# A change to a kernel

A Trainium2 kernel in Tile. Each change is traced through the code before it is run; then its result is given, and at the end why.

## The inputs

From the reference program:

~~~python
kernel_name = 'mk_adj_preln_d4_adj_256_7b1ac9'
~~~

The reference program's inputs, by name, type and shape:

~~~text
x: float32 [128, 128, 256]
adj: float32 [128, 128]
L0_gnn_edge_bias: float32 [128, 256]
L0_gnn_gate_weight: float32 [256, 1]
L0_gnn_bias_gate: float32 [128, 1]
L0_gnn_out_edge_bias: float32 [128, 256]
L0_gnn_out_gate_weight: float32 [256, 1]
L0_gnn_out_bias_gate: float32 [128, 1]
L0_gnn_loop_gate: float32 [256, 1]
L1_gnn_Wqkv: float32 [256, 768]
L1_gnn_Wo: float32 [256, 256]
L2_gnn_W1: float32 [256, 512]
L2_gnn_W2: float32 [512, 1024]
L2_gnn_W3: float32 [1024, 256]
L3_gnn_W1: float32 [512, 256]
L3_gnn_b1: float32 [512]
L3_gnn_g1: float32 [512]
L3_gnn_be1: float32 [512]
L3_gnn_W2: float32 [256, 512]
L3_gnn_b2: float32 [256]
L3_gnn_g2: float32 [256]
L3_gnn_be2: float32 [256]
~~~

## The kernel

This version passes the check below.

~~~python
from contextlib import ExitStack
import concourse.bass as bass
import concourse.tile as tile
from concourse import mybir
from concourse.masks import make_identity
from concourse._compat import with_exitstack
FP = mybir.dt.float32
AF = mybir.ActivationFunctionType
ALU = mybir.AluOpType
AX = mybir.AxisListType
PSUM = bass.MemoryType.PSUM
DRAM = bass.MemoryType.DRAM
P = 128
LN_EPS = 1e-5
BN_EPS = 1e-5
NEG = -1e30
@with_exitstack
def kernel_body(
    ctx: ExitStack,
    tc: tile.TileContext,
    x: bass.AP,
    adj: bass.AP,
    edge_bias: bass.AP,
    gate_weight: bass.AP,
    bias_gate: bass.AP,
    out_edge_bias: bass.AP,
    out_gate_weight: bass.AP,
    out_bias_gate: bass.AP,
    loop_gate: bass.AP,
    Wqkv: bass.AP,
    Wo: bass.AP,
    W1: bass.AP,
    W2: bass.AP,
    W3: bass.AP,
    bW1: bass.AP,
    b1: bass.AP,
    g1: bass.AP,
    be1: bass.AP,
    bW2: bass.AP,
    b2: bass.AP,
    g2: bass.AP,
    be2: bass.AP,
    out: bass.AP,
):
    nc = tc.nc
    B, N, D = x.shape
    G = 4
    NG = B // G
    T = G * N
    DC = D // P
    H1 = W1.shape[1]
    HC1 = H1 // P
    H2 = W2.shape[1]
    HC2 = H2 // P
    F1 = bW1.shape[0]
    FC = F1 // P
    assert N == P and T == 512 and D == 256 and H1 == 512 and B % G == 0
    const = ctx.enter_context(tc.tile_pool(name="const", bufs=1))
    scratch = ctx.enter_context(tc.tile_pool(name="scratch", bufs=1, space=DRAM))
    psum = ctx.enter_context(tc.tile_pool(name="psum", bufs=8, space=PSUM))
    def bank(shape, name):
        return psum.tile(shape, FP, tag="bank", name=name)
    def rows(w):
        return w.rearrange("(c p) f -> p c f", p=P)
    ident = const.tile([P, P], FP, name="ident")
    make_identity(nc, ident)
    adj_sb = const.tile([P, P], FP, name="adj_sb")
    nc.sync.dma_start(adj_sb, adj)
    zs = ExitStack()
    zp = zs.enter_context(tc.tile_pool(name="zp", bufs=2, side="right"))
    ZT = {}
    passA = ExitStack()
    weights = passA.enter_context(tc.tile_pool(name="weights", bufs=1))
    xin = passA.enter_context(tc.tile_pool(name="xin", bufs=4))
    X = {}
    def load_x(g):
        X[g] = xin.tile([P, G, D], FP, tag="x", name=f"x_{g}")
        nc.sync.dma_start(X[g], x[g * G : (g + 1) * G].rearrange("b n d -> n b d"))
    load_x(0)
    w1 = weights.tile([P, DC, H1], FP, name="w1")
    w2 = weights.tile([P, HC1, H2], FP, name="w2")
    w3 = weights.tile([P, HC2, D], FP, name="w3")
    eb = weights.tile([P, D], FP, name="eb")
    oeb = weights.tile([P, D], FP, name="oeb")
    gw = weights.tile([P, 3, D], FP, name="gw")
    gb = const.tile([P, 3], FP, name="gb")
    nhalf = const.tile([P, 8], FP, name="nhalf")
    adjT = const.tile([P, P], FP, name="adjT")
    ain = const.tile([P, P], FP, name="ain")
    aout = const.tile([P, P], FP, name="aout")
    maskb = const.tile([P, P], FP, name="maskb")
    a2T = const.tile([P, P], FP, name="a2T")
    ahT = const.tile([P, P], FP, name="ahT")
    m_qk = weights.tile([P, DC, D], FP, name="m_qk")
    w_vo = weights.tile([P, DC, D], FP, name="w_vo")
    bw1T = weights.tile([P, DC, F1], FP, name="bw1T")
    NV = 3 * FC + 3 * DC
    vecs = const.tile([P, NV], FP, name="vecs")
    stats1 = const.tile([P, FC, NG, 6], FP, name="stats1")
    stats2 = const.tile([P, DC, NG, 6], FP, name="stats2")
    nc.gpsimd.memset(nhalf, -0.5)
    nc.gpsimd.memset(gb, 0.0)
    for i, v in enumerate((gate_weight, out_gate_weight, loop_gate)):
        nc.scalar.dma_start(
            gw[:, i, :], bass.AP(tensor=v.tensor, offset=v.offset, ap=[[0, P], [1, D]])
        )
    nc.scalar.dma_start(gb[:, 0:1], bias_gate)
    nc.scalar.dma_start(gb[:, 1:2], out_bias_gate)
    w = passA.enter_context(tc.tile_pool(name="work", bufs=2))
    small = passA.enter_context(tc.tile_pool(name="small", bufs=4))
    wide1 = w.tile([P, HC2 * T], FP, tag="h2T", name="wide1", bufs=1)
    wide2 = w.tile([P, 3 * HC2 * T // 4], FP, tag="h2s", name="wide2", bufs=1)
    taken = {}
    def part_of(tile_, *shape):
        n = 1
        for k in shape:
            n *= k
        at = taken.get(id(tile_), 0)
        taken[id(tile_)] = at + n
        flat = tile_[:, at : at + n]
        return flat.rearrange("p (a b) -> p a b", a=shape[0]) if len(shape) == 2 else flat
    wqkv, wT = part_of(wide2, DC, 3 * D), part_of(wide2, 3 * DC, D)
    wo = part_of(wide1, DC, D)
    bw1, bw2, bw2t = part_of(wide1, FC, D), part_of(wide1, DC, F1), part_of(wide1, FC, D)
    an, anT, dscr, f = (part_of(wide1, P) for _ in range(4))
    pos = dscr
    vrow = small.tile([NV, P], FP, name="vrow", bufs=1)
    deg = small.tile([P, 4], FP, name="deg", bufs=1)
    dinv = small.tile([P, 1], FP, name="dinv", bufs=1)
    nc.sync.dma_start(wqkv, rows(Wqkv))
    nc.sync.dma_start(wo, rows(Wo))
    nc.sync.dma_start(eb, edge_bias)
    nc.sync.dma_start(oeb, out_edge_bias)
    load_x(1)
    nc.sync.dma_start(w1, rows(W1))
    nc.sync.dma_start(w2, rows(W2))
    load_x(2)
    nc.sync.dma_start(w3, rows(W3))
    nc.sync.dma_start(bw1, rows(bW1))
    nc.sync.dma_start(bw2, rows(bW2))
    at = 0
    for v in (b1, g1, be1, b2, g2, be2):
        k = v.shape[0] // P
        nc.sync.dma_start(vrow[at : at + k, :], v.rearrange("(c p) -> c p", p=P))
        at += k
    def inv_sqrt(dst, src, eps):
        if eps:
            nc.vector.tensor_scalar(dst, src, eps, None, ALU.add)
            src = dst
        nc.gpsimd.tensor_tensor(dst, src, nhalf[:, : dst.shape[1]], ALU.pow)
    BW2T = scratch.tile([P, FC, D], FP, name="BW2T")
    def turned(dst, src, nr, name):
        ncol = src.shape[-1] // P
        for c in range(ncol):
            pt = bank([P, nr, P], f"{name}_{c}")
            for r in range(nr):
                nc.tensor.transpose(pt[:, r, :], src[:, r, c * P : (c + 1) * P], ident)
            nc.scalar.copy(dst[:, c, :].rearrange("p (r q) -> p r q", r=nr), pt)
    pa = bank([P, P], "pa")
    nc.tensor.transpose(pa, adj_sb, ident)
    nc.vector.tensor_copy(adjT, pa)
    for dst, src in ((ain, adj_sb), (aout, adjT)):
        nc.vector.tensor_scalar(pos, src, 0.0, None, ALU.is_gt)
        nc.vector.scalar_tensor_tensor(f, src, 0.0, pos, ALU.min, ALU.add)
        nc.vector.tensor_tensor(dst, f, adj_sb, ALU.mult)
    SETS = {}
    def prepare():
        turned(wT, wqkv, DC, "wqkvT")
        for dst, l0, right, name in (
            (m_qk, 0, wT[:, DC : 2 * DC, :], "pqk"),
            (w_vo, 2 * DC, wo, "pvo"),
        ):
            for i in range(DC):
                pw = bank([P, D], f"{name}_{i}")
                for j in range(DC):
                    nc.tensor.matmul(
                        pw, wT[:, l0 + j, i * P : (i + 1) * P], right[:, j, :],
                        start=(j == 0), stop=(j == DC - 1),
                    )
                nc.scalar.copy(dst[:, i, :], pw)
        yield
        nc.gpsimd.affine_select(
            out=maskb, in_=adj_sb, compare_op=ALU.is_ge, fill=NEG, base=0,
            pattern=[[-1, P]], channel_multiplier=1,
        )
        SETS["q"], SETS["v"] = seven_of(m_qk, "m_qk"), seven_of(w_vo, "w_vo")
        yield
        nc.vector.tensor_tensor(a2T, adjT, adjT, ALU.mult)
        SETS["1"] = seven_of(w1, "w1")
        yield
        SETS["2"] = seven_of(w2, "w2")
        SETS["3"] = seven_of(w3, "w3")
        yield
        turned(bw1T, bw1, FC, "bw1T")
        turned(bw2t, bw2, DC, "bw2T")
        nc.sync.dma_start(BW2T, bw2t)
        yield
        nc.vector.tensor_tensor(an, adj_sb, ident, ALU.add)
        nc.vector.tensor_tensor(anT, adjT, ident, ALU.add)
        nc.vector.tensor_reduce(deg[:, 0:1], anT, AX.X, ALU.add)
        nc.vector.tensor_reduce(deg[:, 1:2], an, AX.X, ALU.add)
        nc.vector.scalar_tensor_tensor(
            dscr, an, 1.0, ident, ALU.mult, ALU.mult, accum_out=deg[:, 2:3]
        )
        nc.vector.tensor_tensor(deg[:, 3:4], deg[:, 0:1], deg[:, 1:2], ALU.add)
        nc.vector.tensor_tensor(deg[:, 3:4], deg[:, 3:4], deg[:, 2:3], ALU.subtract)
        inv_sqrt(dinv, deg[:, 3:4], 0.0)
        nc.vector.tensor_scalar(an, an, dinv, None, ALU.mult)
        ph = bank([P, P], "ph")
        nc.tensor.transpose(ph, an, ident)
        nc.vector.tensor_scalar(ahT, ph, dinv, None, ALU.mult)
        pv = bank([P, NV], "pv")
        nc.tensor.transpose(pv, vrow, ident[:NV, :NV])
        nc.vector.tensor_copy(vecs, pv)
        yield
        SETS["b"] = seven_of(bw1T, "bw1T")
    o1 = 3 * FC
    b1_c, g1_c, be1_c = (vecs[:, i * FC : (i + 1) * FC] for i in range(3))
    b2_c, g2_c, be2_c = (vecs[:, o1 + i * DC : o1 + (i + 1) * DC] for i in range(3))
    LAST = NG - 1
    Z = [scratch.tile([P, FC, T], FP, name=f"z_{g}") for g in range(NG)]
    X3 = [scratch.tile([P, G, D], FP, name=f"x3_{g}") for g in range(NG)]
    def norm(g, layer):
        xt = X[g]
        st = small.tile([P, G, 6], FP, tag="st", name=f"st{layer}_{g}")
        mv = small.tile([P, G, 2], FP, tag="mv", name=f"mv{layer}_{g}")
        for b in range(G):
            nc.vector.bn_stats(st[:, b, :], xt[:, b, :])
        for b in range(G):
            nc.vector.bn_aggr(mv[:, b, :], st[:, b, :])
        rs = small.tile([P, G], FP, tag="rs", name=f"rs{layer}_{g}")
        inv_sqrt(rs, mv[:, :, 1], LN_EPS)
        sh = small.tile([P, G], FP, tag="sh", name=f"sh{layer}_{g}")
        nc.vector.scalar_tensor_tensor(sh, mv[:, :, 0], -1.0, rs, ALU.mult, ALU.mult)
        h = w.tile([P, G, D], FP, tag="h", name=f"h{layer}_{g}", bufs=3)
        for b in range(G):
            nc.scalar.activation(
                h[:, b, :], xt[:, b, :], AF.Relu, bias=sh[:, b : b + 1], scale=rs[:, b : b + 1]
            )
        return h
    def mixed(dst, src, aT, name):
        for c in range(src.shape[-1] // P):
            pm = bank([P, G, P], f"{name}_{c}")
            for b in range(G):
                nc.tensor.matmul(
                    pm[:, b, :], src[:, b, c * P : (c + 1) * P], aT, start=True, stop=True
                )
            nc.vector.tensor_copy(dst[:, c, :], pm.rearrange("p b n -> p (b n)"))
    def quarters(a):
        k, t = a.shape[1] // 2, a.shape[2] // 2
        return a[:, :k, :t], a[:, k:, :t], a[:, :k, t:], a[:, k:, t:]
    def seven_of(b, name):
        b11, b21, b12, b22 = quarters(b)
        extra = weights.tile([P, 3, b.shape[1] // 2, b.shape[2] // 2], FP, name=f"{name}_s")
        t1, t2, t4n = (extra[:, i] for i in range(3))
        nc.gpsimd.tensor_tensor(t1, b12, b11, ALU.subtract)
        nc.gpsimd.tensor_tensor(t2, b22, t1, ALU.subtract)
        nc.gpsimd.tensor_tensor(t4n, b21, t2, ALU.subtract)
        nc.gpsimd.tensor_tensor(b12, b22, b12, ALU.subtract)
        return b11, b21, b22, t4n, t1, t2, b12
    def sums(engine, a, extra, s3=None):
        a11, a12, a21, a22 = a
        s3 = a21 if s3 is None else s3
        s1, s2, s4 = (extra[:, i] for i in range(3))
        engine.tensor_tensor(s1, a21, a22, ALU.add)
        engine.tensor_tensor(s2, s1, a11, ALU.subtract)
        engine.tensor_tensor(s4, a12, s2, ALU.subtract)
        engine.tensor_tensor(s3, a11, a21, ALU.subtract)
        return a11, a12, s4, a22, s1, s2, s3
    def quarters_t(aT):
        return quarters(aT)
    def rows_by_half(a_r, b_r, wide):
        def product(r, pb, first):
            nk = a_r[r].shape[1]
            for rr in range(2):
                for c in range(nk):
                    nc.tensor.matmul(
                        pb[:, rr, :], a_r[r][:, c, rr * P : (rr + 1) * P], b_r[r][:, c, :wide],
                        start=(first and rr == 0 and c == 0), stop=(c == nk - 1),
                        skip_group_check=True,
                    )
        return product
    def columns_by_half(a_r, b_r, j0):
        def product(r, pb, first):
            nk = a_r[r].shape[1]
            for jj in range(2):
                at = (j0 + jj) * P
                for c in range(nk):
                    nc.tensor.matmul(
                        pb[:, jj, :], b_r[r][:, c, at : at + P], a_r[r][:, c, :],
                        start=(first and jj == 0 and c == 0), stop=(c == nk - 1),
                        skip_group_check=True,
                    )
        return product
    def seven(product, put, shape, name):
        def kept(pb, i):
            t = w.tile(shape, FP, tag="kept", name=f"{name}_t{i}", bufs=6)
            nc.scalar.copy(t, pb)
            return t
        px = bank(shape, f"{name}_x")
        product(0, px, True)
        t1 = kept(px, 1)
        yield
        py = bank(shape, f"{name}_y")
        product(1, py, True)
        put((0, 0), py, t1)
        yield
        pz = bank(shape, f"{name}_z")
        product(4, pz, True)
        t5 = kept(pz, 5)
        yield
        product(5, px, False)
        t2 = kept(px, 2)
        yield
        product(2, pz, False)
        put((0, 1), pz, t2)
        yield
        product(6, px, False)
        put((1, 1), px, t5)
        yield
        product(3, px, False)
        put((1, 0), px, None)
        yield
    def layer0(g):
        xt = X[g]
        h = norm(g, 0)
        yield
        gl = small.tile([P, G, 3], FP, tag="gl", name=f"gl_{g}")
        gs = w.tile([P, D], FP, tag="gs", name=f"gs_{g}", bufs=1)
        for b in range(G):
            for i in range(3):
                nc.vector.scalar_tensor_tensor(
                    gs, h[:, b, :], 1.0, gw[:, i, :], ALU.mult, ALU.mult,
                    accum_out=gl[:, b, i : i + 1],
                )
            if b == 1:
                yield
        nc.vector.tensor_tensor(gl, gl, gb[:, None, :].to_broadcast([P, G, 3]), ALU.add)
        gt = small.tile([P, G, 3], FP, tag="gt", name=f"gt_{g}")
        nc.scalar.activation(gt, gl, AF.Sigmoid)
        yield
        um = w.tile([P, 2, G, D], FP, tag="um", name=f"m_{g}", bufs=1)
        bias = um[:, 0]
        cmb, cmbT = (
            um[:, 1, 2 * k : 2 * k + 2, :].rearrange("p a (b n) -> p (a b) n", n=P) for k in range(2)
        )
        for b in range(G):
            nc.scalar.activation(bias[:, b, :], eb, AF.Copy, scale=gt[:, b, 0:1])
            nc.scalar.activation(cmb[:, b, :], ain, AF.Copy, scale=gt[:, b, 0:1])
            nc.vector.scalar_tensor_tensor(
                cmb[:, b, :], aout, gt[:, b, 1:2], cmb[:, b, :], ALU.mult, ALU.add
            )
            nc.vector.scalar_tensor_tensor(
                cmb[:, b, :], ident, gt[:, b, 2:3], cmb[:, b, :], ALU.mult, ALU.add
            )
        yield
        for b in range(G):
            nc.vector.scalar_tensor_tensor(
                bias[:, b, :], oeb, gt[:, b, 1:2], bias[:, b, :], ALU.mult, ALU.add
            )
        pc = bank([P, G, P], f"pc_{g}")
        for b in range(G):
            nc.tensor.transpose(pc[:, b, :], cmb[:, b, :], ident)
        nc.vector.tensor_copy(cmbT, pc)
        yield
        for q in range(G // 2):
            pm = bank([P, 2, D], f"pm_{g}_{q}")
            for r in range(2):
                b = 2 * q + r
                nc.tensor.matmul(pm[:, r, :], cmbT[:, b, :], h[:, b, :], start=True, stop=True)
            half = slice(2 * q, 2 * q + 2)
            nc.vector.tensor_tensor(bias[:, half, :], pm, bias[:, half, :], ALU.add)
        yield
        nc.vector.scalar_tensor_tensor(xt, bias, 0.0, xt, ALU.max, ALU.add)
        yield
    def layer1(g):
        xt = X[g]
        h = norm(g, 1)
        yield
        hT = w.tile([P, DC, T], FP, tag="dT", name=f"hT_{g}", bufs=2)
        for c in range(DC):
            pt = bank([P, G, P], f"pt_{g}_{c}")
            for b in range(G):
                nc.tensor.transpose(pt[:, b, :], h[:, b, c * P : (c + 1) * P], ident)
            nc.scalar.copy(hT[:, c, :], pt.rearrange("p b n -> p (b n)"))
        ex = w.tile([P, 4, 1, T // 2], FP, tag="ex", name=f"hs_{g}", bufs=2)
        hs = sums(nc.vector, quarters_t(hT), ex, ex[:, 3])
        yield
        qv = w.tile([P, 2, DC, 2, D], FP, tag="qv", name=f"qv_{g}", bufs=1)
        def product(r, pb, first):
            nc.tensor.matmul(
                pb[:, 0, :], SETS["q"][r][:, 0, :], hs[r][:, 0, :],
                start=first, stop=True, skip_group_check=True,
            )
            for rr in range(2):
                nc.tensor.matmul(
                    pb[:, 1, rr * P : (rr + 1) * P], hs[r][:, 0, rr * P : (rr + 1) * P],
                    SETS["v"][r][:, 0, :], start=False, stop=True, skip_group_check=True,
                )
        def put(ij, pb, other):
            dst = qv[:, ij[0], ij[1]]
            if other is None:
                nc.scalar.copy(dst, pb)
            else:
                nc.vector.tensor_tensor(dst, pb, other, ALU.add)
        yield from seven(product, put, [P, 2, D], f"pqv_{g}")
        def v_of(b):
            return qv[:, b // 2, :, 1, (b % 2) * P : (b % 2 + 1) * P]
        ps = bank([P, G, P], f"ps_{g}")
        for b in range(G):
            for c in range(DC):
                nc.tensor.matmul(
                    ps[:, b, :], qv[:, b // 2, c, 0, (b % 2) * P : (b % 2 + 1) * P],
                    hT[:, c, b * P : (b + 1) * P],
                    start=(c == 0), stop=(c == DC - 1),
                )
        p = w.tile([P, G, P], FP, tag="p", name=f"p_{g}", bufs=1)
        nc.vector.scalar_tensor_tensor(
            p, ps, 1.0 / D**0.5, maskb[:, None, :].to_broadcast([P, G, P]), ALU.mult, ALU.add
        )
        nmax = small.tile([P, G], FP, tag="nmax", name=f"nmax_{g}")
        nc.vector.tensor_reduce(nmax, p, AX.X, ALU.max, negate=True)
        psumr = small.tile([P, G], FP, tag="psumr", name=f"psumr_{g}")
        for b in range(G):
            nc.scalar.activation(
                p[:, b, :], p[:, b, :], AF.Exp, bias=nmax[:, b : b + 1],
                accum_out=psumr[:, b : b + 1],
            )
        rsum = small.tile([P, G], FP, tag="rsum", name=f"rsum_{g}")
        nc.vector.reciprocal(rsum, psumr)
        yield
        pp = bank([P, G, P], f"pp_{g}")
        for b in range(G):
            nc.tensor.transpose(pp[:, b, :], p[:, b, :], ident)
        pT = w.tile([P, G, P], FP, tag="pT", name=f"pT_{g}", bufs=1)
        nc.vector.tensor_copy(pT, pp)
        yield
        for q in range(G // 2):
            py = bank([P, 2, D], f"py_{g}_{q}")
            for r in range(2):
                b = 2 * q + r
                nc.tensor.matmul(py[:, r, :], pT[:, b, :], v_of(b), start=True, stop=True)
            for r in range(2):
                b = 2 * q + r
                nc.vector.scalar_tensor_tensor(
                    xt[:, b, :], py[:, r, :], rsum[:, b : b + 1], xt[:, b, :], ALU.mult, ALU.add
                )
        yield
        h = norm(g, 2)
        yield
        mT = w.tile([P, DC, T], FP, tag="dT", name=f"mT_{g}", bufs=2)
        mixed(mT, h, a2T, f"pm2_{g}")
        ex = w.tile([P, 3, 1, T // 2], FP, tag="ex", name=f"ms_{g}", bufs=2)
        ms = sums(nc.vector, quarters_t(mT), ex)
        yield
        u = w.tile([P, G, H1], FP, tag="um", name=f"u_{g}", bufs=1)
        def put(ij, pb, other):
            i, j = ij
            dst = u[:, 2 * i : 2 * i + 2, j * H1 // 2 : (j + 1) * H1 // 2]
            if other is None:
                nc.scalar.activation(dst, pb, AF.Relu)
            else:
                nc.vector.tensor_tensor(dst, pb, other, ALU.add)
                nc.scalar.activation(dst, dst, AF.Relu)
        yield from seven(
            rows_by_half(ms, SETS["1"], H1 // 2), put, [P, 2, H1 // 2], f"pu_{g}"
        )
        uT = w.tile([P, HC1, T], FP, tag="uT", name=f"uT_{g}", bufs=1)
        mixed(uT, u, a2T, f"pmu_{g}")
        ex = w.tile([P, 3, HC1 // 2, T // 2], FP, tag="us", name=f"us_{g}", bufs=1)
        US[g] = sums(nc.vector, quarters_t(uT), ex)
        yield
    def layer2(g):
        xt, us = X[g], US[g]
        h2T = w.tile([P, HC2, T], FP, tag="h2T", name=f"h2T_{g}", bufs=1)
        a11, a12, a21, a22 = quarters_t(h2T)
        ex = w.tile([P, 3, HC2 // 2, T // 2], FP, tag="h2s", name=f"h2s_{g}", bufs=1)
        h2s = (a11, a12, ex[:, 2], a22, ex[:, 0], ex[:, 1], a21)
        def wide(q):
            def put(ij, pb, other):
                i, j = ij
                j = j * HC2 // 2 + 2 * q
                dst = h2T[:, j : j + 2, i * T // 2 : (i + 1) * T // 2]
                if other is None:
                    nc.scalar.activation(dst, pb, AF.Relu)
                    mine = slice(2 * q, 2 * q + 2)
                    sums(
                        nc.vector if q else nc.gpsimd,
                        [a[:, mine] for a in (a11, a12, a21, a22)], ex[:, :, mine],
                    )
                else:
                    nc.vector.tensor_tensor(dst, pb, other, ALU.add)
                    nc.scalar.activation(dst, dst, AF.Relu)
            return seven(
                columns_by_half(us, SETS["2"], 2 * q), put, [P, 2, T // 2], f"p2_{g}_{q}"
            )
        s = w.tile([P, G, D], FP, tag="qv", name=f"s_{g}", bufs=1)
        def put_s(ij, pb, other):
            i, j = ij
            dst = s[:, 2 * i : 2 * i + 2, j * P : (j + 1) * P]
            if other is None:
                nc.scalar.copy(dst, pb)
            else:
                nc.vector.tensor_tensor(dst, pb, other, ALU.add)
        yield from wide(0)
        late = wide(1)
        for _ in range(6):
            yield next(late)
        third = seven(rows_by_half(h2s, SETS["3"], P), put_s, [P, 2, P], f"p3_{g}")
        yield next(third)
        yield from late
        yield from third
        for q in range(G // 2):
            pr = bank([P, 2, D], f"pr_{g}_{q}")
            nc.tensor.matmul(pr, a2T, s[:, 2 * q : 2 * q + 2, :], start=True, stop=True)
            nc.vector.tensor_tensor(
                xt[:, 2 * q : 2 * q + 2, :], pr, xt[:, 2 * q : 2 * q + 2, :], ALU.add
            )
        nc.gpsimd.dma_start(X3[g], xt)
        yield
    def layer3(g):
        h = norm(g, 3)
        yield
        gT = w.tile([P, DC, T], FP, tag="dT", name=f"gT_{g}", bufs=2)
        mixed(gT, h, ahT, f"pg_{g}")
        ex = w.tile([P, 3, 1, T // 2], FP, tag="ex", name=f"gs_{g}", bufs=2)
        gs = sums(nc.gpsimd, quarters_t(gT), ex)
        yield
        z = ZT[g] = [zp.tile([P, 2, T], FP, tag="z", name=f"zo_{g}_{j}") for j in range(2)]
        done = []
        def put(ij, pb, other):
            i, j = ij
            dst = z[j][:, :, i * T // 2 : (i + 1) * T // 2]
            if other is None:
                nc.scalar.copy(dst, pb)
            else:
                nc.vector.tensor_tensor(dst, pb, other, ALU.add)
            done.append(j)
            if done.count(j) == 2:
                for jj in range(2):
                    nc.vector.bn_stats(stats1[:, 2 * j + jj, g, :], z[j][:, jj, :])
                if g != LAST:
                    nc.sync.dma_start(Z[g][:, 2 * j : 2 * j + 2, :], z[j])
        yield from seven(columns_by_half(gs, SETS["b"], 0), put, [P, 2, T // 2], f"pz_{g}")
    TURN = "CCBCABBCDABCBBCABDDCBADCDDBDCDCBACBBCACACCCbBCBBCBCBBCBCBCBd"
    US = {}
    AHEAD = 3
    def part(f, g):
        return f(g) if 0 <= g < NG else iter(())
    FILL = "apaapaaaaBBABBBBBBBpBABBBApBABBpABBpABBABB"
    stream = {"a": layer0(0), "p": prepare(), "B": layer1(0), "A": part(layer0, 1)}
    for k in FILL:
        next(stream[k])
    assert all(next(stream[k], k) == k for k in "aAB")
    bs, ds = part(layer1, 1), stream["p"]
    next(bs)
    for g in range(NG):
        if g + AHEAD < NG:
            load_x(g + AHEAD)
        stream = {
            "A": part(layer0, g + 2), "B": bs, "C": layer2(g), "D": ds,
            "b": part(layer1, g + 2), "d": layer3(g),
        }
        for k in TURN:
            next(stream[k], None)
        assert all(next(stream[k], k) == k for k in "ABCD")
        bs, ds = stream["b"], stream["d"]
    for _ in ds:
        pass
    passA.close()
    def bn_affine(stats, nch, gam, bet, name, bias=None):
        mv = const.tile([P, nch, 2], FP, name=f"mv_{name}")
        for j in range(nch):
            nc.vector.bn_aggr(mv[:, j, :], stats[:, j].rearrange("p g s -> p (g s)"))
        mean = mv[:, :, 0]
        if bias is not None:
            mean = const.tile([P, nch], FP, name=f"mean_{name}")
            nc.vector.tensor_tensor(mean, mv[:, :, 0], bias, ALU.add)
        sc = const.tile([P, nch], FP, name=f"sc_{name}")
        inv_sqrt(sc, mv[:, :, 1], BN_EPS)
        nc.vector.tensor_tensor(sc, sc, gam, ALU.mult)
        sh = const.tile([P, nch], FP, name=f"sh_{name}")
        nc.vector.tensor_tensor(sh, mean, sc, ALU.mult)
        nc.vector.tensor_tensor(sh, bet, sh, ALU.subtract)
        if bias is not None:
            part = const.tile([P, nch], FP, name=f"part_{name}")
            nc.vector.tensor_tensor(part, bias, sc, ALU.mult)
            nc.vector.tensor_tensor(sh, sh, part, ALU.add)
        return sc, sh
    keep = ctx.enter_context(tc.tile_pool(name="keep", bufs=1, reuse_waits="tile"))
    O = [keep.tile([P, DC, T], FP, name=f"o_{g}") for g in range(NG)]
    EARLY = 6
    x3p = ctx.enter_context(tc.tile_pool(name="x3p", bufs=EARLY, reuse_waits="tile"))
    zin = zs.enter_context(
        tc.tile_pool(name="zin", bufs=3, side="right", reuse_waits="tile")
    )
    bw2T = keep.tile([P, FC, D], FP, name="bw2T")
    nc.scalar.dma_start(bw2T, BW2T)
    ORDER = [LAST, *range(LAST)]
    AT_ONCE = 3
    R = {}
    def load_z(n):
        z = zin.tile([P, FC, T], FP, tag="zi", name=f"zi_{ORDER[n]}")
        nc.sync.dma_start(z, Z[ORDER[n]])
        ZT[ORDER[n]] = [z[:, j, :] for j in range(FC)]
    def load_x3(g, pool, tag):
        R[g] = pool.tile([P, G, D], FP, tag=tag, name=f"x3i_{g}")
        nc.gpsimd.dma_start(R[g], X3[g])
    for n in range(1, 1 + AT_ONCE):
        load_z(n)
    sc1, sh1 = bn_affine(stats1, FC, g1_c, be1_c, "bn1", b1_c)
    ZT[LAST] = [z[:, jj, :] for z in ZT[LAST] for jj in range(2)]
    for n, g in enumerate(ORDER):
        z = ZT[g]
        for j in range(FC):
            nc.scalar.activation(
                z[j], z[j], AF.Relu,
                bias=sh1[:, j : j + 1], scale=sc1[:, j : j + 1],
            )
        for i in range(DC):
            po = bank([P, T], f"po_{g}_{i}")
            for j in range(FC):
                nc.tensor.matmul(
                    po, bw2T[:, j, i * P : (i + 1) * P], z[j],
                    start=(j == 0), stop=(j == FC - 1),
                )
            nc.vector.tensor_scalar(O[g][:, i, :], po, b2_c[:, i : i + 1], None, ALU.add)
            nc.vector.bn_stats(stats2[:, i, g, :], O[g][:, i, :])
        if n + 1 + AT_ONCE < NG:
            load_z(n + 1 + AT_ONCE)
        if n % 4 == 3 and n // 4 < EARLY:
            load_x3(n // 4, x3p, "x3")
    zs.close()
    late = ctx.enter_context(tc.tile_pool(name="late", bufs=9, reuse_waits="tile"))
    def load_later(g):
        load_x3(g, *((late, "x3l") if EARLY <= g < EARLY + 9 or g % 5 > 1 else (x3p, "x3")))
    for g in range(EARLY, EARLY + 9):
        load_later(g)
    sc2, sh2 = bn_affine(stats2, DC, g2_c, be2_c, "bn2")
    for g in range(NG):
        x3 = R[g]
        for i in range(DC):
            nc.scalar.activation(
                O[g][:, i, :], O[g][:, i, :], AF.Identity,
                bias=sh2[:, i : i + 1], scale=sc2[:, i : i + 1],
            )
        for q in range(G // 2):
            pt = bank([P, 2, D], f"pto_{g}_{q}")
            for r in range(2):
                b = 2 * q + r
                for i in range(DC):
                    nc.tensor.transpose(
                        pt[:, r, i * P : (i + 1) * P], O[g][:, i, b * P : (b + 1) * P], ident
                    )
            half = slice(2 * q, 2 * q + 2)
            nc.vector.tensor_tensor(x3[:, half, :], pt, x3[:, half, :], ALU.add)
            at = g * G + 2 * q
            nc.sync.dma_start(out[at : at + 2].rearrange("b n d -> n b d"), x3[:, half, :])
        if g + EARLY + 9 < NG:
            load_later(g + EARLY + 9)
_INS = [
    "x", "adj", "L0_gnn_edge_bias", "L0_gnn_gate_weight", "L0_gnn_bias_gate",
    "L0_gnn_out_edge_bias", "L0_gnn_out_gate_weight", "L0_gnn_out_bias_gate",
    "L0_gnn_loop_gate", "L1_gnn_Wqkv", "L1_gnn_Wo", "L2_gnn_W1", "L2_gnn_W2",
    "L2_gnn_W3", "L3_gnn_W1", "L3_gnn_b1", "L3_gnn_g1", "L3_gnn_be1", "L3_gnn_W2",
    "L3_gnn_b2", "L3_gnn_g2", "L3_gnn_be2",
]
_OUTS = [((128, 128, 256), "float32")]
def kernel(**inputs):
    import numpy as _np
    import concourse.bacc as _bacc
    import concourse.tile as _tile
    from concourse import mybir as _mybir
    from concourse.bass_utils import run_bass_kernel_spmd as _run
    nc = _bacc.Bacc("TRN2", target_bir_lowering=False, num_devices=1)
    arrays, args = {}, []
    for name in _INS:
        a = _np.ascontiguousarray(inputs[name])
        arrays[f"in_{name}_dram"] = a
        args.append(nc.dram_tensor(f"in_{name}_dram", a.shape, _mybir.dt.from_np(a.dtype), kind="ExternalInput").ap())
    for i, (shape, dtype) in enumerate(_OUTS):
        dt = _mybir.dt.from_np(_np.dtype(dtype))
        args.append(nc.dram_tensor(f"out_{i}_dram", shape, dt, kind="ExternalOutput").ap())
    with _tile.TileContext(nc) as tc:
        kernel_body(tc, *args)
    r = _run(nc, [arrays], core_ids=[0])
    got = tuple(r.results[0][f"out_{i}_dram"] for i in range(len(_OUTS)))
    return got[0]
~~~

## The check

Each version is built for the chip and then run in the instruction-level simulator with its race detector on. The run must end, and the outputs must be finite and agree with the reference within bounds. A version can fail by a data race, a semaphore race, a deadlock, NaN or inf, wrong values, a read of memory that it has not written, or a refusal by the build. The simulator fills memory that was never written with NaN and refuses most reads of bytes that still belong to an earlier tile. Tile gives a tile its slot at its first write; tiles of one tag take their slots in the order in which the code first writes them, while other ready work may be reordered; a deadlock over slots is found when the kernel is built.

## Change 1, to the kernel above

~~~diff
--- before.py
+++ after.py
@@ -148,7 +148,26 @@
             nc.vector.tensor_scalar(dst, src, eps, None, ALU.add)
             src = dst
         nc.gpsimd.tensor_tensor(dst, src, nhalf[:, : dst.shape[1]], ALU.pow)
+    def quarters(a):
+        k, t = a.shape[1] // 2, a.shape[2] // 2
+        return a[:, :k, :t], a[:, k:, :t], a[:, :k, t:], a[:, k:, t:]
+    def set_of(b, extra):
+        b11, b21, b12, b22 = quarters(b)
+        return b11, b21, b22, extra[:, 2], extra[:, 0], extra[:, 1], b12
+    def seven_of(b, name, extra=None):
+        b11, b21, b12, b22 = quarters(b)
+        if extra is None:
+            extra = weights.tile([P, 3, b.shape[1] // 2, b.shape[2] // 2], FP, name=f"{name}_s")
+        operands = set_of(b, extra)
+        t4n, t1, t2 = operands[3:6]
+        nc.gpsimd.tensor_tensor(t1, b12, b11, ALU.subtract)
+        nc.gpsimd.tensor_tensor(t2, b22, t1, ALU.subtract)
+        nc.gpsimd.tensor_tensor(t4n, b21, t2, ALU.subtract)
+        nc.gpsimd.tensor_tensor(b12, b22, b12, ALU.subtract)
+        return operands
     BW2T = scratch.tile([P, FC, D], FP, name="BW2T")
+    BW2S = scratch.tile([P, 3, FC // 2, D // 2], FP, name="BW2S")
+    bw2s = bw1[:, :3, :].rearrange("p a (b c) -> p a b c", b=FC // 2)
     def turned(dst, src, nr, name):
         ncol = src.shape[-1] // P
         for c in range(ncol):
@@ -193,6 +212,8 @@
         yield
         turned(bw1T, bw1, FC, "bw1T")
         turned(bw2t, bw2, DC, "bw2T")
+        seven_of(bw2t, "bw2t", bw2s)
+        nc.sync.dma_start(BW2S, bw2s)
         nc.sync.dma_start(BW2T, bw2t)
         yield
         nc.vector.tensor_tensor(an, adj_sb, ident, ALU.add)
@@ -229,35 +250,25 @@
         for b in range(G):
             nc.vector.bn_aggr(mv[:, b, :], st[:, b, :])
         rs = small.tile([P, G], FP, tag="rs", name=f"rs{layer}_{g}")
-        inv_sqrt(rs, mv[:, :, 1], LN_EPS)
+        nc.gpsimd.tensor_scalar(rs, mv[:, :, 1], LN_EPS, None, ALU.add)
+        nc.gpsimd.tensor_tensor(rs, rs, nhalf[:, :G], ALU.pow)
         sh = small.tile([P, G], FP, tag="sh", name=f"sh{layer}_{g}")
-        nc.vector.scalar_tensor_tensor(sh, mv[:, :, 0], -1.0, rs, ALU.mult, ALU.mult)
+        nc.gpsimd.tensor_scalar(sh, mv[:, :, 0], -1.0, None, ALU.mult)
+        nc.gpsimd.tensor_tensor(sh, sh, rs, ALU.mult)
         h = w.tile([P, G, D], FP, tag="h", name=f"h{layer}_{g}", bufs=3)
         for b in range(G):
             nc.scalar.activation(
                 h[:, b, :], xt[:, b, :], AF.Relu, bias=sh[:, b : b + 1], scale=rs[:, b : b + 1]
             )
         return h
-    def mixed(dst, src, aT, name):
+    def mixed(dst, src, aT, name, evict):
         for c in range(src.shape[-1] // P):
             pm = bank([P, G, P], f"{name}_{c}")
             for b in range(G):
                 nc.tensor.matmul(
                     pm[:, b, :], src[:, b, c * P : (c + 1) * P], aT, start=True, stop=True
                 )
-            nc.vector.tensor_copy(dst[:, c, :], pm.rearrange("p b n -> p (b n)"))
-    def quarters(a):
-        k, t = a.shape[1] // 2, a.shape[2] // 2
-        return a[:, :k, :t], a[:, k:, :t], a[:, :k, t:], a[:, k:, t:]
-    def seven_of(b, name):
-        b11, b21, b12, b22 = quarters(b)
-        extra = weights.tile([P, 3, b.shape[1] // 2, b.shape[2] // 2], FP, name=f"{name}_s")
-        t1, t2, t4n = (extra[:, i] for i in range(3))
-        nc.gpsimd.tensor_tensor(t1, b12, b11, ALU.subtract)
-        nc.gpsimd.tensor_tensor(t2, b22, t1, ALU.subtract)
-        nc.gpsimd.tensor_tensor(t4n, b21, t2, ALU.subtract)
-        nc.gpsimd.tensor_tensor(b12, b22, b12, ALU.subtract)
-        return b11, b21, b22, t4n, t1, t2, b12
+            evict(dst[:, c, :], pm.rearrange("p b n -> p (b n)"))
     def sums(engine, a, extra, s3=None):
         a11, a12, a21, a22 = a
         s3 = a21 if s3 is None else s3
@@ -292,9 +303,9 @@
                         skip_group_check=True,
                     )
         return product
-    def seven(product, put, shape, name):
+    def seven(product, put, shape, name, pool=None):
         def kept(pb, i):
-            t = w.tile(shape, FP, tag="kept", name=f"{name}_t{i}", bufs=6)
+            t = (pool or w).tile(shape, FP, tag="kept", name=f"{name}_t{i}", bufs=6)
             nc.scalar.copy(t, pb)
             return t
         px = bank(shape, f"{name}_x")
@@ -382,7 +393,8 @@
             pt = bank([P, G, P], f"pt_{g}_{c}")
             for b in range(G):
                 nc.tensor.transpose(pt[:, b, :], h[:, b, c * P : (c + 1) * P], ident)
-            nc.scalar.copy(hT[:, c, :], pt.rearrange("p b n -> p (b n)"))
+            evict = nc.vector.tensor_copy if c else nc.scalar.copy
+            evict(hT[:, c, :], pt.rearrange("p b n -> p (b n)"))
         ex = w.tile([P, 4, 1, T // 2], FP, tag="ex", name=f"hs_{g}", bufs=2)
         hs = sums(nc.vector, quarters_t(hT), ex, ex[:, 3])
         yield
@@ -449,7 +461,7 @@
         h = norm(g, 2)
         yield
         mT = w.tile([P, DC, T], FP, tag="dT", name=f"mT_{g}", bufs=2)
-        mixed(mT, h, a2T, f"pm2_{g}")
+        mixed(mT, h, a2T, f"pm2_{g}", nc.scalar.copy)
         ex = w.tile([P, 3, 1, T // 2], FP, tag="ex", name=f"ms_{g}", bufs=2)
         ms = sums(nc.vector, quarters_t(mT), ex)
         yield
@@ -466,7 +478,7 @@
             rows_by_half(ms, SETS["1"], H1 // 2), put, [P, 2, H1 // 2], f"pu_{g}"
         )
         uT = w.tile([P, HC1, T], FP, tag="uT", name=f"uT_{g}", bufs=1)
-        mixed(uT, u, a2T, f"pmu_{g}")
+        mixed(uT, u, a2T, f"pmu_{g}", nc.vector.tensor_copy)
         ex = w.tile([P, 3, HC1 // 2, T // 2], FP, tag="us", name=f"us_{g}", bufs=1)
         US[g] = sums(nc.vector, quarters_t(uT), ex)
         yield
@@ -485,7 +497,7 @@
                     nc.scalar.activation(dst, pb, AF.Relu)
                     mine = slice(2 * q, 2 * q + 2)
                     sums(
-                        nc.vector if q else nc.gpsimd,
+                        nc.vector,
                         [a[:, mine] for a in (a11, a12, a21, a22)], ex[:, :, mine],
                     )
                 else:
@@ -522,9 +534,9 @@
         h = norm(g, 3)
         yield
         gT = w.tile([P, DC, T], FP, tag="dT", name=f"gT_{g}", bufs=2)
-        mixed(gT, h, ahT, f"pg_{g}")
+        mixed(gT, h, ahT, f"pg_{g}", nc.vector.tensor_copy)
         ex = w.tile([P, 3, 1, T // 2], FP, tag="ex", name=f"gs_{g}", bufs=2)
-        gs = sums(nc.gpsimd, quarters_t(gT), ex)
+        gs = sums(nc.vector, quarters_t(gT), ex)
         yield
         z = ZT[g] = [zp.tile([P, 2, T], FP, tag="z", name=f"zo_{g}_{j}") for j in range(2)]
         done = []
@@ -547,26 +559,27 @@
     AHEAD = 3
     def part(f, g):
         return f(g) if 0 <= g < NG else iter(())
-    FILL = "apaapaaaaBBABBBBBBBpBABBBApBABBpABBpABBABB"
-    stream = {"a": layer0(0), "p": prepare(), "B": layer1(0), "A": part(layer0, 1)}
-    for k in FILL:
-        next(stream[k])
-    assert all(next(stream[k], k) == k for k in "aAB")
-    bs, ds = part(layer1, 1), stream["p"]
-    next(bs)
-    for g in range(NG):
-        if g + AHEAD < NG:
-            load_x(g + AHEAD)
-        stream = {
-            "A": part(layer0, g + 2), "B": bs, "C": layer2(g), "D": ds,
-            "b": part(layer1, g + 2), "d": layer3(g),
-        }
-        for k in TURN:
-            next(stream[k], None)
-        assert all(next(stream[k], k) == k for k in "ABCD")
-        bs, ds = stream["b"], stream["d"]
-    for _ in ds:
-        pass
+    with tc.manual_schedule(engines={mybir.EngineType.PE, mybir.EngineType.DVE, mybir.EngineType.Activation}):
+        FILL = "apaapaaaaBBABBBBBBBpBABBBApBABBpABBpABBABB"
+        stream = {"a": layer0(0), "p": prepare(), "B": layer1(0), "A": part(layer0, 1)}
+        for k in FILL:
+            next(stream[k])
+        assert all(next(stream[k], k) == k for k in "aAB")
+        bs, ds = part(layer1, 1), stream["p"]
+        next(bs)
+        for g in range(NG):
+            if g + AHEAD < NG:
+                load_x(g + AHEAD)
+            stream = {
+                "A": part(layer0, g + 2), "B": bs, "C": layer2(g), "D": ds,
+                "b": part(layer1, g + 2), "d": layer3(g),
+            }
+            for k in TURN:
+                next(stream[k], None)
+            assert all(next(stream[k], k) == k for k in "ABCD")
+            bs, ds = stream["b"], stream["d"]
+        for _ in ds:
+            pass
     passA.close()
     def bn_affine(stats, nch, gam, bet, name, bias=None):
         mv = const.tile([P, nch, 2], FP, name=f"mv_{name}")
@@ -589,54 +602,90 @@
         return sc, sh
     keep = ctx.enter_context(tc.tile_pool(name="keep", bufs=1, reuse_waits="tile"))
     O = [keep.tile([P, DC, T], FP, name=f"o_{g}") for g in range(NG)]
-    EARLY = 6
+    EARLY, LATE = 4, 11
     x3p = ctx.enter_context(tc.tile_pool(name="x3p", bufs=EARLY, reuse_waits="tile"))
     zin = zs.enter_context(
         tc.tile_pool(name="zin", bufs=3, side="right", reuse_waits="tile")
     )
+    zw = zs.enter_context(tc.tile_pool(name="zw", bufs=2, side="right", reuse_waits="tile"))
     bw2T = keep.tile([P, FC, D], FP, name="bw2T")
     nc.scalar.dma_start(bw2T, BW2T)
+    bw2s = keep.tile([P, 3, FC // 2, D // 2], FP, name="bw2s_late")
+    nc.scalar.dma_start(bw2s, BW2S)
+    BW2R = set_of(bw2T, bw2s)
     ORDER = [LAST, *range(LAST)]
     AT_ONCE = 3
     R = {}
     def load_z(n):
         z = zin.tile([P, FC, T], FP, tag="zi", name=f"zi_{ORDER[n]}")
         nc.sync.dma_start(z, Z[ORDER[n]])
-        ZT[ORDER[n]] = [z[:, j, :] for j in range(FC)]
+        ZT[ORDER[n]] = [z[:, :FC // 2, :], z[:, FC // 2 :, :]]
     def load_x3(g, pool, tag):
         R[g] = pool.tile([P, G, D], FP, tag=tag, name=f"x3i_{g}")
         nc.gpsimd.dma_start(R[g], X3[g])
+    def second(g):
+        zl, zr = ZT[g]
+        ex = zw.tile([P, 2, FC // 2, T // 2], FP, tag="zs", name=f"zs_{g}")
+        a11, a21, a12, a22 = (z[:, :, i * T // 2 : (i + 1) * T // 2] for z in (zl, zr) for i in range(2))
+        s1, s2 = ex[:, 0], ex[:, 1]
+        a_r = a11, a12, a12, a22, s1, s2, a21
+        for j in range(FC):
+            z = ZT[g][j // 2][:, j % 2, :]
+            nc.scalar.activation(
+                z, z, AF.Relu, bias=sh1[:, j : j + 1], scale=sc1[:, j : j + 1],
+            )
+            yield
+        nc.vector.tensor_tensor(s1, a21, a22, ALU.add)
+        nc.vector.tensor_tensor(a21, a11, a21, ALU.subtract)
+        nc.vector.tensor_tensor(s2, s1, a11, ALU.subtract)
+        yield
+        def product(r, pb, first):
+            for c in range(FC // 2):
+                nc.tensor.matmul(
+                    pb, BW2R[r][:, c, :], a_r[r][:, c, :],
+                    start=(first and c == 0), stop=(c == FC // 2 - 1), skip_group_check=True,
+                )
+            if r == 1:
+                nc.vector.tensor_tensor(a12, a12, s2, ALU.subtract)
+        done = []
+        def put(ij, pb, other):
+            i, j = ij
+            dst = O[g][:, j, i * T // 2 : (i + 1) * T // 2]
+            if other is None:
+                nc.scalar.copy(dst, pb)
+            else:
+                nc.vector.tensor_tensor(dst, pb, other, ALU.add)
+            done.append(j)
+            if done.count(j) == 2:
+                nc.vector.bn_stats(stats2[:, j, g, :], O[g][:, j, :])
+        yield from seven(product, put, [P, T // 2], f"po_{g}", zw)
     for n in range(1, 1 + AT_ONCE):
         load_z(n)
     sc1, sh1 = bn_affine(stats1, FC, g1_c, be1_c, "bn1", b1_c)
-    ZT[LAST] = [z[:, jj, :] for z in ZT[LAST] for jj in range(2)]
+    PREPARE = FC + 1
+    now = second(LAST)
+    for _ in range(PREPARE + 1):
+        next(now)
     for n, g in enumerate(ORDER):
-        z = ZT[g]
-        for j in range(FC):
-            nc.scalar.activation(
-                z[j], z[j], AF.Relu,
-                bias=sh1[:, j : j + 1], scale=sc1[:, j : j + 1],
-            )
-        for i in range(DC):
-            po = bank([P, T], f"po_{g}_{i}")
-            for j in range(FC):
-                nc.tensor.matmul(
-                    po, bw2T[:, j, i * P : (i + 1) * P], z[j],
-                    start=(j == 0), stop=(j == FC - 1),
-                )
-            nc.vector.tensor_scalar(O[g][:, i, :], po, b2_c[:, i : i + 1], None, ALU.add)
-            nc.vector.bn_stats(stats2[:, i, g, :], O[g][:, i, :])
+        then = second(ORDER[n + 1]) if n + 1 < NG else iter(())
+        for _ in range(PREPARE):
+            next(now)
+            next(then, None)
+        next(then, None)
+        for _ in now:
+            pass
+        now = then
         if n + 1 + AT_ONCE < NG:
             load_z(n + 1 + AT_ONCE)
         if n % 4 == 3 and n // 4 < EARLY:
             load_x3(n // 4, x3p, "x3")
     zs.close()
-    late = ctx.enter_context(tc.tile_pool(name="late", bufs=9, reuse_waits="tile"))
+    late = ctx.enter_context(tc.tile_pool(name="late", bufs=LATE, reuse_waits="tile"))
     def load_later(g):
-        load_x3(g, *((late, "x3l") if EARLY <= g < EARLY + 9 or g % 5 > 1 else (x3p, "x3")))
-    for g in range(EARLY, EARLY + 9):
+        load_x3(g, *((x3p, "x3") if g % (EARLY + LATE) < EARLY else (late, "x3l")))
+    for g in range(EARLY, EARLY + LATE):
         load_later(g)
-    sc2, sh2 = bn_affine(stats2, DC, g2_c, be2_c, "bn2")
+    sc2, sh2 = bn_affine(stats2, DC, g2_c, be2_c, "bn2", b2_c)
     for g in range(NG):
         x3 = R[g]
         for i in range(DC):
@@ -656,8 +705,8 @@
             nc.vector.tensor_tensor(x3[:, half, :], pt, x3[:, half, :], ALU.add)
             at = g * G + 2 * q
             nc.sync.dma_start(out[at : at + 2].rearrange("b n d -> n b d"), x3[:, half, :])
-        if g + EARLY + 9 < NG:
-            load_later(g + EARLY + 9)
+        if g + EARLY + LATE < NG:
+            load_later(g + EARLY + LATE)
 _INS = [
     "x", "adj", "L0_gnn_edge_bias", "L0_gnn_gate_weight", "L0_gnn_bias_gate",
     "L0_gnn_out_edge_bias", "L0_gnn_out_gate_weight", "L0_gnn_out_bias_gate",
~~~

### Trace

1. Diff in order.
   - `quarters` and `seven_of` move up; `set_of` is new. `seven_of` may take a given `extra`.
   - DRAM `BW2S` is new, and `bw2s` is a view of `bw1[:, :3, :]`.
   - `prepare` splits `bw2t` in place and stores both results.
   - `norm` moves four small operations to GpSimd.
   - Evictions and `sums` change engine, and `seven` takes a pool.
   - The main loop goes inside `tc.manual_schedule` for PE, DVE and Activation.
   - `EARLY, LATE = 4, 11`; pool `zw` and tile `bw2s_late` are new.
   - The second product becomes `second(g)`, a seven-product form. `b2_c` moves into `bn_affine`.
   - `load_later` is reindexed.

2. `bw2s`: does it overwrite `bw1` too early? `bw1` is [128,4,256], so the view is [128,3,2,128], the shape of `BW2S`. The reader of `bw1` is `turned(bw1T, bw1, FC, "bw1T")`, two lines earlier. Both are slices of `wide1`, so Tile orders the GpSimd writes after those transposes. `wide1` holds 512+1024+1024+1024+4·128 = 4096 elements, so `bw2t` and `an` lie elsewhere. `h2T_0` shares the slot and is first written at layer2's second step, after the six `p` of `FILL`; its slot also waits for both DMA reads. Closed.

3. `nc.gpsimd.tensor_tensor(b12, b22, b12, ALU.subtract)` changes `bw2t` before `dma_start(BW2T, bw2t)`. Is the altered quarter expected later? `set_of(bw2T, bw2s)` returns `b12` in the last place as the ready difference, with `extra[:,2]`, `[0]`, `[1]` as t4n, t1, t2. This matches what was stored. `BW2S` and `BW2T` are DRAM tiles, so load follows store.

4. `norm` on GpSimd: `mv`, `rs`, `sh` and `nhalf` are all in SBUF. The Trainium skill's PSUM page bars GpSimd only from PSUM. `rs` is (var+eps)^-0.5 and `sh` is -mean·rs, as before. Each step depends through a tile, so Tile places the waits between GpSimd instructions. The eviction callables take (dst, src), and ScalarE and VectorE both read PSUM.

5. Pinned order: can a tile wait for a slot freed only by a later instruction of a pinned engine? Code order is safe if the live tiles of each tag, in code order, never exceed its slots. Steps of `TURN`, numbered by position: layer0 A1 at 5, A4 at 22, A6 at 38, A7 at 40. Layer1 B2 at 3, B4 at 7, B9 at 21, B10 at 27, B12 at 35, B13 at 36, B14 at 46, B16 at 49, with its last steps at the end of the turn. Layer2 C2 at 2, C15 at 42, C16 at 43, C22 at 57. Layer3 D2 at 9, D9 at 30. The unchanged assertions require every generator to be exhausted by the end of its turn, so B22 belongs to that tail, well after C15.

6. Single slots.
   - `um`: `m_g` lives 22–40 and `u_g` from 49 to the tail; the next A4 is in the next turn.
   - `qv`: layer1 lives 7–35, and `s_g` lives 43–57.
   - `uT` and `us` are written in the tail and last read at C15 at the latest, position 42 of the next turn, before the next write.
   - `h2T` and `h2s` live at most from position 2 to C21 at 55.
   - `p` and `pT` live between B10 and B12.

   None overlaps itself.

7. Multiple slots.
   - `dT`(2): hT 3–27, gT 9–30, mT 46–tail; at most two.
   - `ex`(2): 3–17, 9–26, 46–tail; at most two.
   - `h`(3): layer1's from b (44) to 3, layer3's from d (59) to 9, layer0's 5–38, second norm 36–46; at most two or three.
   - `kept`(6): each `seven` holds at most two, and the third of layer2 starts after its predecessor's `t5` is consumed at C13. Three streams give six.
   - Banks(8): each of three streams holds px and perhaps pz, six in all, plus one transient whose eviction follows it in the code. Seven fit.

   `FILL` runs fewer streams at once. `load_x(g+3)` needs `X[g-1]`, whose last readers, the `X3` store and layer3's norm, are in the previous turn. `zp` slots free on sync DMAs, which wait on no later compute. The pinned order has a serial solution.

8. Algebra of `second`. The comprehension gives zl/first half = a11, zl/second = a21, zr/first = a12, zr/second = a22, matching the unpacking. s1 = a21+a22 is computed before a21 becomes a11-a21, and s2 = s1-a11. `seven` visits r = 0,1,4,5,2,6,3. a12 is read by r=1, then replaced by a12-s2, then read by r=2. Tile orders each because they share tiles. r=5 reads s2, r=6 reads the new a21. These are the operands of the passing `sums`.

9. Accumulation: `start=(first and c == 0)` is true for r = 0, 1 and 4 at c = 0 only, each opening its own bank (256 fp32 of 512). Later products add into px or pz with bits set over all 256 columns, so the flag rule on the PSUM page is met. Does any read see a half-filled `O`? Puts come (0,0),(0,1),(1,1),(1,0); `done.count(j) == 2` fires for j=1 after (1,1), and j=0 after (1,0), both halves then written.

10. Generator trips. `second` yields 4+1+7. The prologue takes six, through r=0. Trip n takes five more from `now`, six from `then`, then drains `now`. At n=0 `then` is for ORDER[1], loaded among 1..3. At n=28 no further z beyond 31 is loaded. At n=31 `then` is empty and `next(then, None)` is safe. `zi` for n+4 reuses the buffer of n+1, whose remaining readers come next trip and do not depend on that DMA.

11. Bias: O lacks b2. `bn_affine(..., b2_c)` yields bet-(mean+b)·sc+b·sc, the correct shift; the variance is unaffected.

12. x3 indices: g=0..3 load at n=3,7,11,15 into x3p; 4..14 go to `late`. Trip 0 loads 15 (15%15=0, x3p, freed by 0), trip 4 loads 19 (late, freed by 4), trip 16 loads 31 (x3p). Slots rotate in the order of use.

13. Space in bytes. const: 4096+32+32+96+3072+1536+320 = 9184. keep: 131072+4096+3072 = 138240. x3p 16384, zin 24576, zp 8192, zw 8192+6144 = 14336. Sum 210912 against about 208 KiB (224 KiB less 16 KiB, per the skill's SBUF page). After `zs.close()`: 9184+138240+16384+45056 = 208864. Both fit, the first by about 1,900 bytes. Pass A gains no SBUF tile.

14. Forecast: no failure has been found. The riskiest new access is the in-place a12 update between r=1 and r=2, closed by Tile's tracking on the shared z tile; next are the pinned order, closed by the live ranges of steps 6 and 7, and the tight space sum. What remains uncertain is the pinning call's inner behaviour, so a pass is expected.

Verdict before the run: it passes the check (chance of passing: 82 in 100).

### Result

The version deadlocked.

~~~text
DeadlockException: Deadlock detected!
Tile x_4_1201 (needed by I-1202, InstDMACopy from kernel.py::78) is waiting for a slot of tag 'x' of pool 'xin' (bufs=4); all of that tag's slots are held by x_0_79, x_1_123, x_2_127, x_3_713.
Tile pc_1_612 (needed by I-613, InstMatmult from kernel.py::374) is waiting for a slot of tag 'bank' of pool 'psum' (bufs=8); all of that tag's slots are held by bw1T_0_574, bw1T_1_580, bw2T_0_586, bw2T_1_590, bw2T_2_594, bw2T_3_598, pu_0_x_564, pu_0_y_569.
Tile u_0_563 (needed by I-572, InstTensorTensor from kernel.py::475) is waiting for a slot of tag 'um' of pool 'work' (bufs=1); all of that tag's slots are held by m_1_546.
If the tiles on a line above must be live at the same time, raise bufs= for their tag or give some of them another tag.
  line 733, in kernel: with _tile.TileContext(nc) as tc:
~~~

## Trying a fix

The third line is the root: `u_0` waits for the one `um` slot, held by `m_1`. Counting characters of `FILL`, A4 is 29th and first writes `m_1`; A5, A6 and A7 are 33rd, 37th and 40th, and A7 still reads its `bias`. B16, the 31st, first writes `u_0` in `put`. The added `tc.manual_schedule` pins DVE to code order, so this TensorTensor blocks the later DVE instructions that would free `m_1`. The ACT and PE work behind it then holds the eight banks that `pc_1` needs, and `x_0` is never freed for `x_4`. Step 7 dismissed `FILL` without this count. A repair must put A7 before B16. Reordering `FILL` does that without more space or less pinning; `TURN` already has A7 40th and B16 48th.

~~~diff
--- before.py
+++ after.py
@@ -561,5 +561,5 @@
         return f(g) if 0 <= g < NG else iter(())
     with tc.manual_schedule(engines={mybir.EngineType.PE, mybir.EngineType.DVE, mybir.EngineType.Activation}):
-        FILL = "apaapaaaaBBABBBBBBBpBABBBApBABBpABBpABBABB"
+        FILL = "apaapaaaaBBABBBBBBBpBABBBApBABAAApBBpBBBBB"
         stream = {"a": layer0(0), "p": prepare(), "B": layer1(0), "A": part(layer0, 1)}
         for k in FILL:
~~~

A4 to A7 now stand at 29, 31, 32 and 33, and B16 at 35, so `m_1` is dead before `u_0` is written. The string keeps 7 a, 6 p, 7 A and 22 B, and every weight set still precedes its use. B15 holds one bank across layer0's transient banks, far below eight. No space is added. The live ranges in `TURN`, recounted, fit every tag; a later fault in the second product or the tight space remains possible. Chance of passing: 85 in 100.

The patched version passed the check.

The run confirms that reordering `FILL` cures the fault with the pinning and the single `um` slot kept; the patched version was not run on a chip. It gives up the start-up interleaving of A5 to A7 with B16 and later steps. "A repair must put A7 before B16" is too strong: A4 after B22, or a separate slot, would also break the cycle. "The ACT and PE work behind it then holds the eight banks" fits six of them: `pu_0_y` is the bank that the waiting write itself reads, and `pu_0_x` was opened before it and is kept for later products. `TURN` needs no mending.

## Why change 1 failed

The rule that decides follows from the code and the stated slot rule: with an engine's order fixed, no write on it may wait for a slot that cannot be freed until a later instruction of the same engine has run. Before the change, the same `FILL` and the same single slot were safe because a free scheduler could let layer0(1)'s remaining work overtake the waiting write.

On a chip. The build stops while the instructions are being ordered, so no program exists and nothing reaches a chip.

The trace in hindsight. Steps 5 to 7 failed. Step 5 asked the right question, whether a slot is "freed only by a later instruction of a pinned engine", but applied it only to `TURN`. Step 7 dismissed the rest with "`FILL` runs fewer streams at once", as if fewer streams meant no overlap. Step 6's "None overlaps itself" is false for `um` in `FILL`.

Step 7's closing "The pinned order has a serial solution" and step 14's "closed by the live ranges of steps 6 and 7" are false for the same reason. In the patched version the live ranges of `um` no longer overlap in `FILL` either.

Step 7's bank count, seven with "one transient", is a count in code order and is not the fault; the full banks of the message followed from the `um` wait.

Smaller miscounts in `TURN`: layer1's fourteenth and sixteenth steps are at 45 and 48, not 46 and 49; layer2's last two are at 56 and 58, not 55 and 57; `d` is at 60, not 59. None of them makes tiles of `um` overlap: `u_g` starts at 48, still after the last read of `m_g` at 40. Step 1's "moves four small operations to GpSimd" is a miscount as well: the `pow` was already there, one add moved, and one `scalar_tensor_tensor` became two GpSimd operations.

To carry over. When a change pins engines to code order, list for each tag the first write and last read over every issue sequence, the start-up string as well as the steady turn; a tag whose next tile is first written while all its slots still have reads to come deadlocks when every read that could free one stands behind that write in a pinned order, though a free scheduler could reorder around it.
